# A change to a kernel

A Trainium2 kernel in raw Bass for eight cores. Each change is traced through the code before it is run; then its result is given, and at the end why.

## The inputs

The reference program's inputs, by name, type and shape, before any split over the cores:

~~~text
x: float32 [32, 256, 256]
ctx_1024: float32 [32, 256, 256]
itok_BxS2_4_31999: int32 [32, 256]
ctxb_2048x64: float32 [32, 256, 64]
L0_xattn_A: float32 [64, 64]
L0_xattn_Bmat: float32 [256, 64]
L0_xattn_Cmat: float32 [64, 256]
L0_xattn_W_in: float32 [256, 256]
L0_xattn_b_in: float32 [256]
L0_xattn_W_qkv: float32 [768, 256]
L0_xattn_b_qkv: float32 [768]
L0_xattn_W_o: float32 [256, 256]
L0_xattn_b_o: float32 [256]
L0_xattn_W_prog: float32 [256, 64]
L0_xattn_b_prog: float32 [256]
L0_xattn_g1: float32 [256]
L0_xattn_beta1: float32 [256]
L0_xattn_g2: float32 [256]
L0_xattn_beta2: float32 [256]
~~~

## The kernel

This version passes the check below. Parts that the changes do not touch are left out, as marked.

~~~python
from contextlib import ExitStack
import concourse.bass as bass
from concourse import mybir
F32 = mybir.dt.float32
F32R = mybir.dt.float32r
ALU = mybir.AluOpType
ACT = mybir.ActivationFunctionType
AX = mybir.AxisListType
P = 128
EPS = 1e-5
CORES = 8
def xattn_seq_kernel(nc, x, ctx_in, probs, wkvT, wqT, vectors, pack, rows, wprog, out):
    B, T, H = x.shape
    PR = probs.shape[2]
    S = PR
    HD = 32
    NH = H // HD
    NG = H // P
    NJ = P // HD
    NC = T // P
    SCALE = float(HD) ** -0.5
    TO = P // B
    NK = T // TO
    HV = HD + 1
    NS = 3
    assert TO == 32 and 2 * S == P and pack.shape[1] == 2 * NG * H + NG * S + H + S
    stack = ExitStack()
    with stack:
        def sb(name, shape, dt=F32):
            return stack.enter_context(nc.sbuf_tensor(name, shape, dt))
        def sem(name):
            return stack.enter_context(nc.semaphore(name))
        def sems(name, n):
            return [sem(f"{name}{i}") for i in range(n)]
        ident = sb("ident", [P, P])
        ones = sb("ones", [P, P])
        ones_r = sb("ones_r", [P, P], F32R)
# ... lines 38 to 45 left out
        wprogT = sb("wprogT", [PR, H])
        prob_in = sb("prob_in", [P, B, NC * PR])
        prob_meanT = sb("prob_meanT", [PR, B, TO])
        wu_raw = sb("wu_raw", [P, NG, S])
# ... lines 50 to 57 left out
        aT2 = packed[:, 2 * NG * H + NG * S + H:]
        g1, beta1, bq, bk, bv, g2, beta2, b_in = [vecs[:, i] for i in range(8)]
        x_in = sb("x_in", [P, B, NC, H])
        c_in = sb("c_in", [P, B, NC, H])
        stat1 = sb("stat1", [P, B, 4, 6])
        mv1 = sb("mv1", [P, B, 4, 2])
        rstd1 = sb("rstd1", [P, B, 4])
        xnT = [sb(f"xnT{i}", [P, NG, T]) for i in range(2)]
        cnT = [sb(f"cnT{i}", [P, NG, T]) for i in range(2)]
        qT = [sb(f"qT{i}", [P, NG, T]) for i in range(B)]
        kT = [sb(f"kT{i}", [P, NG, T]) for i in range(B)]
        v_aug = sb("v_aug", [P, B, NC, NH, HV])
        neg_max = sb("neg_max", [P, NG, NC, P])
        neg_maxT = [sb(f"neg_maxT{i}", [P, NG, T], F32R) for i in range(2)]
        probs_exp = [sb(f"probs_exp{i}", [P, NH, NC, T]) for i in range(B)]
        first_max = sb("first_max", [P, NG])
        first_bias = sb("first_bias", [P, NG])
        first_rows = sb("first_rows", [P, NG, T])
        first_probs = sb("first_probs", [P, NG, NC, P])
        resid = sb("resid", [P, NK, H])
        rinv = sb("rinv", [P, NH])
        o_sb = sb("o_sb", [P, NH, HD])
        oT_first = sb("oT_first", [P, NG, P])
        oT = sb("oT", [P, NG, P])
        stat2 = sb("stat2", [P, 6])
        mv2 = sb("mv2", [P, 2])
        nmean2 = sb("nmean2", [P, 1])
        rstd2 = sb("rstd2", [P, 1])
        xn2 = sb("xn2", [P, H])
        xn2T = sb("xn2T", [P, NG, P])
        out_sb = sb("out_sb", [P, 2, H])
        yu = sb("yu", [P, NK, B, TO])
        unit = [stack.enter_context(nc.psum_tensor(f"unit{i}", [P, 4, T], F32)) for i in range(NS)]
        bank = [stack.enter_context(nc.psum_tensor(f"bank{i}", [P, 2, T], F32)) for i in range(2)]
        flat0 = bank[0][:].rearrange("p a b -> p (a b)")
        values_v = flat0[:, 0:NH * HV].rearrange("p (h d) -> p h d", d=HV)
        u_bank = bank[1][S:P, 1, 0:P]
        turn_bank = bank[1][:, 0, :].rearrange("p (g t) -> p g t", g=NG)
        y_bank = [bank[1][:, 1, :]] + [unit[2][:, 2, :]] * (NK - 1)
        z_bank = unit[0][0:S, 0, 0:B]
        out_bank = [unit[1][:, 2 * i, :] for i in range(2)]
        clock_bank = unit[2][P - HD:P, 0:2].rearrange("p a b -> p (a b)")
        consts_pool = sem("consts_pool")
        consts_dve = sem("consts_dve")
        ones_done = sem("ones_done")
        v_ones = sem("v_ones")
        c_loaded = sems("c_loaded", B)
        x_loaded = sems("x_loaded", B)
        vecs_in = sem("vecs_in")
        wkv_in = sem("wkv_in")
        wq_in = sem("wq_in")
        pack_in = sem("pack_in")
        rows_in = sem("rows_in")
        progs_in = sem("progs_in")
        resid_in = sem("resid_in")
        resid_pre = sem("resid_pre")
        c_stat = sems("c_stat", B)
        x_stat = sems("x_stat", B)
        c_moments = sems("c_moments", B)
        x_moments = sems("x_moments", B)
        c_rstd = sems("c_rstd", B)
        x_rstd = sems("x_rstd", B)
        c_normed = sems("c_normed", B)
        x_normed = sems("x_normed", B)
        cT_psum = sem("cT_psum")
        xT_psum = sem("xT_psum")
        k_psum = sem("k_psum")
        q_psum = sem("q_psum")
        v_psum = sem("v_psum")
        turned_psum = sem("turned_psum")
        setup_psum = sem("setup_psum")
        cT_done = sem("cT_done")
        xT_done = sem("xT_done")
        k_done = sem("k_done")
        q_done = sem("q_done")
        v_done = sem("v_done")
        turned_done = sem("turned_done")
        setup_done = sem("setup_done")
        score_psum = sems("score_psum", 2)
        max_done = sem("max_done")
        logit_psum = sems("logit_psum", 2)
        exp_done = sem("exp_done")
        first_psum = sem("first_psum")
# ... lines 141 to 168 left out
        out_done = sem("out_done")
        stored = sems("stored", 2)
        z_ready = sem("z_ready")
        y_ready = sem("y_ready")
        def wait(eng, s, value):
            if value > 0:
                eng.wait_ge(s, value)
# ... lines 176 to 178 left out
        def unit_number(what, s, g, u):
            return 2 * pairs.index((what, s, g)) + u
        def unit_of(what, s, g, u):
            return unit[unit_number(what, s, g, u) % NS]
        singles = [("context", 0), ("x", 0), ("keys", 0), ("queries", 0), ("values", 0), ("context", 1), ("keys", 1), ("x", 1),
                   ("turned", 0), ("queries", 1), ("context", 2), ("values", 1), ("turned", 1), ("x", 2), ("keys", 2),
                   ("context", 3), ("queries", 2), ("turned", 2), ("values", 2), ("x", 3), ("keys", 3), ("turned", 3),
                   ("queries", 3), ("values", 3), ("turned", 4), ("first", 3), ("setup", 0), ("turned", 5),
                   ("first values", 0), ("firstT", 3), ("turned", 6), ("setup", 1), ("turned", 7), ("setup", 2)]
        def bank_number(what, n):
            if (what, n) == ("setup", 2):
                return 1
            return singles.index((what, n)) % 2
        def bank_of(what, n):
            return bank[bank_number(what, n)]
        def bank_before(what, n):
            i = singles.index((what, n))
            same = [one for one in singles[:i] if bank_number(*one) == bank_number(what, n)]
            return same[-1] if same else None
        def single_read(what, n):
            return {"context": (cT_done, n + 1), "x": (xT_done, n + 1), "keys": (k_done, n + 1), "queries": (q_done, n + 1),
                    "values": (v_done, n + 1), "turned": (turned_done, n + 1), "setup": (setup_done, n + 1),
                    "first": (first_exp, 1), "firstT": (firstT_done, 1),
                    "first values": (o_done, 1)}[what]
        last_parts = [(slice(0, H // 2), out_bank[(NK - 1) % 2][:, 0:H // 2]), (slice(H // 2, H), turn_bank[:, 0])]
        block = stack.enter_context(nc.Block())
        @block.sync
        def _(sp):
            def load_c(b):
                sp.dma_start(c_in[:, b], ctx_in[b].rearrange("(c p) h -> p c h", p=P)).then_inc(c_loaded[b], 16)
            def load_x(b):
                sp.dma_start(x_in[:, b], x[b].rearrange("(c p) h -> p c h", p=P)).then_inc(x_loaded[b], 16)
            load_c(0)
            sp.dma_start(vecs[:], vectors).then_inc(vecs_in, 16)
            sp.dma_start(wkv[:], wkvT).then_inc(wkv_in, 16)
            for b in range(1, B):
                load_c(b)
                load_x(b)
            sp.dma_start(packed[:], pack).then_inc(pack_in, 16)
            sp.dma_start(prob_in[:], probs.rearrange("b (p c) s -> p b (c s)", p=P)).then_inc(progs_in, 16)
            sp.dma_start(wprogT[:], wprog).then_inc(progs_in, 16)
            sp.dma_start(row_in[:], rows.unsqueeze(0).broadcast_to([P, 2, H])).then_inc(rows_in, 16)
            for b in range(B):
                sp.dma_start(resid[TO * b:TO * b + TO], x[b].rearrange("(k t) h -> t k h", t=TO)).then_inc(resid_in, 16)
            for k in range(NK):
                sp.wait_ge(out_done, k + 1 + (k == NK - 1))
                sp.dma_start(out[:, TO * k:TO * k + TO], out_sb[:, k % 2]).then_inc(stored[k % 2], 16)
            for n in range(2):
                sp.wait_ge(stored[n], 16 * (NK // 2))
        @block.gpsimd
        def _(pool):
            pool.memset(ident[:], 0.0).then_inc(consts_pool, 1)
            pool.wait_ge(consts_pool, 1)
            pool.affine_select(out=ident[:], in_=ident[:], compare_op=ALU.not_equal, fill=1.0, base=0,
                               pattern=[[-1, P]], channel_multiplier=1).then_inc(consts_pool, 1)
            pool.memset(neg_max[:], 0.0).then_inc(consts_pool, 1)
            pool.wait_ge(consts_dve, 1)
            def deviations(b, first, moments, done):
                pool.wait_ge(moments, 1)
                pool.tensor_tensor(rstd1[:, b, first:first + 2], rstd1[:, b, first:first + 2], minus_half[:], ALU.pow)\
                    .then_inc(done, 1)
            def normalise(src, b, first, rstd, done):
                pool.wait_ge(rstd, 1)
                for c in range(NC):
                    m = first + c
                    last = pool.tensor_scalar(src[:, b, c], src[:, b, c], mv1[:, b, m, 0:1], rstd1[:, b, m:m + 1],
                                              ALU.subtract, ALU.mult)
                last.then_inc(done, 1)
            for b in range(B):
                deviations(b, 2, c_moments[b], c_rstd[b])
                if b == 0:
                    deviations(b, 0, x_moments[b], x_rstd[b])
                if b:
                    normalise(c_in, b, 2, c_rstd[b], c_normed[b])
                    deviations(b, 0, x_moments[b], x_rstd[b])
                    normalise(x_in, b, 0, x_rstd[b], x_normed[b])
            pool.wait_ge(setup_done, 2)
            pool.wait_ge(resid_in, 16 * B)
            for first, last in ((0, 1), (1, NK)):
                pool.tensor_tensor(resid[:, first:last], resid[:, first:last],
                                   bo[:].unsqueeze(1).broadcast_to([P, last - first, H]), ALU.add).then_inc(resid_pre, 1)
            for k in range(NK):
                pool.wait_ge(stats2_done, k + 1)
                pool.tensor_tensor(rstd2[:], rstd2[:], minus_half[:, 0:1], ALU.pow).then_inc(pool_pow2, 1)
                pool.wait_ge(norm2_done, k + 1)
                pool.tensor_tensor(resid[:, k], resid[:, k], mod[:], ALU.add).then_inc(base_done, 1)
        @block.scalar
        def _(act):
            act.dma_start(x_in[:, 0], x[0].rearrange("(c p) h -> p c h", p=P)).then_inc(x_loaded[0], 16)
            act.dma_start(wq[:], wqT).then_inc(wq_in, 16)
            act.wait_ge(consts_dve, 2)
            act.activation(table_seed[:, 0:1], table_seed[:, 1:2], ACT.Exp)
            def context(b):
                act.wait_ge(vecs_in, 16)
                act.wait_ge(cT_psum, b + 1)
                for k in range(NG):
                    last = act.activation(cnT[b % 2][:, k], bank_of("context", b)[:, k], ACT.Identity,
                                          scale=g1[:, k:k + 1], bias=beta1[:, k:k + 1])
                last.then_inc(cT_done, 1)
            def states(b):
                act.wait_ge(xT_psum, b + 1)
                for k in range(NG):
                    last = act.activation(xnT[b % 2][:, k], bank_of("x", b)[:, k], ACT.Identity,
                                          scale=g1[:, k:k + 1], bias=beta1[:, k:k + 1])
                last.then_inc(xT_done, 1)
            def keys(b):
                act.wait_ge(k_psum, b + 1)
                for g in range(NG):
                    last = act.activation(kT[b][:, g], bank_of("keys", b)[:, g], ACT.Identity, bias=bk[:, g:g + 1])
                last.then_inc(k_done, 1)
            def queries(b):
                act.wait_ge(q_psum, b + 1)
                for g in range(NG):
                    last = act.activation(qT[b][:, g], bank_of("queries", b)[:, g], ACT.Identity, bias=bq[:, g:g + 1])
                last.then_inc(q_done, 1)
            def keep_values(b):
                act.wait_ge(v_psum, b + 1)
                act.wait_ge(v_ones, 1)
                for c in range(NC):
                    last = act.activation(v_aug[:, b, c, :, 0:HD],
                                          bank_of("values", b)[:, c].rearrange("p (h d) -> p h d", d=HD), ACT.Identity)
                last.then_inc(v_done, 1)
            def exponentials(s, g, u):
                act.wait_ge(logit_psum[u], 2 * (2 * s + g) + 2)
                act.activation(probs_exp[s][:, NJ * g + 2 * u:NJ * g + 2 * u + 2].rearrange("p j c t -> p (j c) t"),
                               unit_of("logits", s, g, u)[:], ACT.Exp, scale=SCALE).then_inc(exp_done, 1)
            def keep_maxima(s, g):
                act.wait_ge(turned_psum, 2 * s + g + 1)
                act.activation(neg_maxT[s % 2][:, g], bank_of("turned", 2 * s + g)[:, 0], ACT.Identity).then_inc(turned_done, 1)
            def turn_first():
                act.wait_ge(oT_psum, 1)
                act.activation(oT_first[:], turn_bank, ACT.Identity).then_inc(oT_done, 1)
            def setup_input():
                act.wait_ge(setup_psum, 1)
                nat = bank_of("setup", 0)[:, 0, 0:NG * S].rearrange("p (k s) -> p k s", k=NG)
                for k in range(NG):
                    act.activation(wu[:, k], nat[:, k], ACT.Identity, scale=g2[:, k:k + 1])
                act.activation(wu_raw[:], nat, ACT.Identity)
                act.activation(prob_meanT[:], bank_of("setup", 0)[0:PR, 1, 0:B].unsqueeze(2).broadcast_to([PR, B, TO]),
                               ACT.Identity).then_inc(setup_done, 1)
            def first_exponentials():
                act.wait_ge(first_bias_done, 1)
                for g in range(NG):
                    last = act.activation(first_rows[:, g], bank_of("first", B - 1)[:, g], ACT.Exp,
                                          scale=SCALE, bias=first_bias[:, g:g + 1])
                last.then_inc(first_exp, 1)
            def keep_first():
                act.wait_ge(firstT_psum, 1)
                act.activation(first_probs[:].rearrange("p g c t -> p (g c) t"),
                               bank_of("firstT", B - 1)[:].rearrange("p a (c t) -> p (a c) t", t=P), ACT.Identity)\
                    .then_inc(firstT_done, 1)
            context(0)
            keys(0)
            keep_values(0)
            context(1)
            keys(1)
            states(1)
            queries(1)
            exponentials(0, 0, 0)
            context(2)
            keep_values(1)
            exponentials(0, 0, 1)
            states(2)
            keys(2)
            exponentials(0, 1, 0)
            context(3)
            queries(2)
            exponentials(0, 1, 1)
# ... lines 347 to 354 left out
            keep_values(3)
            setup_input()
            first_exponentials()
            exponentials(2, 0, 0)
            exponentials(2, 0, 1)
            keep_first()
            exponentials(2, 1, 0)
            exponentials(2, 1, 1)
            turn_first()
            keep_maxima(3, 0)
            for g in range(NG):
                for u in range(2):
                    exponentials(3, g, u)
            for t in range(1, T):
                act.wait_ge(z_ready, t)
                act.activation(yu[0:S, t // TO, :, t % TO], z_bank, ACT.Silu).then_inc(y_ready, 1)
        @block.vector
        def _(dve):
            dve.memset(minus_half[:], -0.5).then_inc(consts_dve, 1)
            dve.memset(table_seed[:], 0.0).then_inc(consts_dve, 1)
            dve.memset(mean_weight[:], 1.0 / T).then_inc(consts_dve, 1)
            dve.memset(ones[:], 1.0).then_inc(consts_dve, 1)
            dve.memset(v_aug[:, :, :, :, HD:HV], 1.0).then_inc(v_ones, 1)
            dve.memset(yu[0:S, 0, :, 0:1], 0.0).then_inc(y_ready, 1)
            dve.wait_ge(consts_dve, 4)
            dve.tensor_copy(ones_r[:], ones[:]).then_inc(ones_done, 1)
            def statistics(src, b, first, loaded, stat, moments):
                dve.wait_ge(loaded, 16)
                for c in range(NC):
                    ins = dve.bn_stats(stat1[:, b, first + c], src[:, b, c])
                ins.then_inc(stat, 1)
                dve.wait_ge(stat, 1)
                for c in range(NC):
                    ins = dve.bn_aggr(mv1[:, b, first + c], stat1[:, b, first + c])
                ins.then_inc(stat, 1)
                dve.wait_ge(stat, 2)
                dve.tensor_scalar(rstd1[:, b, first:first + 2], mv1[:, b, first:first + 2, 1], EPS, None, ALU.add)\
                    .then_inc(moments, 1)
            def context_statistics(b):
                statistics(c_in, b, 2, c_loaded[b], c_stat[b], c_moments[b])
            def state_statistics(b):
                statistics(x_in, b, 0, x_loaded[b], x_stat[b], x_moments[b])
            def maximum(s, g, u):
                dve.wait_ge(score_psum[u], 2 * (2 * s + g) + 2)
                dve.wait_ge(consts_pool, 3)
                dve.tensor_reduce(neg_max[:, g, :, 2 * HD * u:2 * HD * u + 2 * HD:HD].rearrange("p c j -> p j c"),
                                  unit_of("scores", s, g, u)[:].rearrange("p (j c) t -> p j c t", c=NC),
                                  AX.X, ALU.max, negate=True).then_inc(max_done, 1)
            def keep_maxima(s, g):
                dve.wait_ge(turned_psum, 2 * s + g + 1)
                dve.tensor_copy(neg_maxT[s % 2][:, g], bank_of("turned", 2 * s + g)[:, 0]).then_inc(turned_done, 1)
            def normalise(src, first, rstd, done):
                dve.wait_ge(rstd, 1)
                for c in range(NC):
                    m = first + c
                    last = dve.tensor_scalar(src[:, 0, c], src[:, 0, c], mv1[:, 0, m, 0:1], rstd1[:, 0, m:m + 1],
                                             ALU.subtract, ALU.mult)
                last.then_inc(done, 1)
            context_statistics(0)
            state_statistics(0)
            normalise(c_in, 2, c_rstd[0], c_normed[0])
            normalise(x_in, 0, x_rstd[0], x_normed[0])
            dve.wait_ge(vecs_in, 16)
            dve.wait_ge(xT_psum, 1)
            for k in range(NG):
                last = dve.tensor_scalar(xnT[0][:, k], bank_of("x", 0)[:, k], g1[:, k:k + 1], beta1[:, k:k + 1],
                                         ALU.mult, ALU.add)
            last.then_inc(xT_done, 1)
            context_statistics(1)
            state_statistics(1)
            dve.wait_ge(q_psum, 1)
            for g in range(NG):
                last = dve.tensor_scalar(qT[0][:, g], bank_of("queries", 0)[:, g], bq[:, g:g + 1], None, ALU.add)
            last.then_inc(q_done, 1)
            context_statistics(2)
            def divide_first():
                dve.wait_ge(o_psum, 2)
                dve.reciprocal(rinv[:], values_v[:, :, HD]).then_inc(dve_rinv, 1)
                dve.wait_ge(dve_rinv, 1)
                dve.tensor_tensor(o_sb[:], values_v[:, :, 0:HD], rinv[:].unsqueeze(2).broadcast_to([P, NH, HD]),
                                  ALU.mult).then_inc(o_done, 1)
            def divide(k):
                dve.wait_ge(later_psum, B * k)
                dve.reciprocal(rinv[:], values_v[:, :, HD]).then_inc(later_rinv, 1)
                dve.wait_ge(later_rinv, k)
                dve.tensor_tensor(o_sb[:], values_v[:, :, 0:HD], rinv[:].unsqueeze(2).broadcast_to([P, NH, HD]),
                                  ALU.mult).then_inc(later_o_done, 1)
            def keep_turned(k):
                dve.wait_ge(laterT_psum, NJ * k)
                dve.tensor_copy(oT[:], turn_bank).then_inc(laterT_done, 1)
            def setup_rows():
                dve.wait_ge(rows_in, 16)
                dve.wait_ge(setup_psum, 2)
                dve.tensor_tensor(bo[:], bank_of("setup", 1)[:, 0], row_in[:, 0], ALU.add)
                dve.tensor_tensor(mod[:], bank_of("setup", 1)[:, 1], row_in[:, 1], ALU.add).then_inc(setup_done, 1)
            def setup_shift():
                dve.wait_ge(setup_psum, 3)
                dve.tensor_copy(bu[S:P, :], bank_of("setup", 2)[S:P, 0, 0:1]).then_inc(setup_done, 1)
            def first_maximum():
                dve.wait_ge(first_psum, NJ)
                dve.tensor_reduce(first_max[:], bank_of("first", B - 1)[:], AX.X, ALU.max, negate=True)\
                    .then_inc(first_max_done, 1)
                dve.wait_ge(first_max_done, 1)
                dve.tensor_scalar(first_bias[:], first_max[:], SCALE, None, ALU.mult).then_inc(first_bias_done, 1)
            maximum(0, 0, 0)
            maximum(0, 0, 1)
# ... lines 461 to 488 left out
            def make_rows(k):
                dve.wait_ge(y_psum, B * (k + 1))
                dve.wait_ge(resid_pre, min(k + 1, 2))
                dve.tensor_tensor(resid[:, k], y_bank[k], resid[:, k], ALU.add).then_inc(x1_done, 1)
                dve.wait_ge(x1_done, k + 1)
                dve.bn_stats(stat2[:], resid[:, k]).then_inc(dve_stat2, 1)
                dve.wait_ge(dve_stat2, k + 1)
                dve.bn_aggr(mv2[:], stat2[:]).then_inc(dve_mv2, 1)
                dve.wait_ge(dve_mv2, k + 1)
                dve.tensor_scalar(nmean2[:], mv2[:, 0:1], -1.0, None, ALU.mult)
                dve.tensor_scalar(rstd2[:], mv2[:, 1:2], EPS, None, ALU.add).then_inc(stats2_done, 1)
                dve.wait_ge(pool_pow2, k + 1)
                dve.tensor_scalar(xn2[:], resid[:, k], nmean2[:], rstd2[:], ALU.add, ALU.mult).then_inc(norm2_done, 1)
            def make_input(k):
                dve.wait_ge(x2T_psum, NJ * (k + 1))
                dve.tensor_copy(xn2T[:], turn_bank).then_inc(x2T_done, 1)
                dve.wait_ge(u_psum, 2 * (k + 1))
                dve.tensor_scalar(yu[S:P, k].rearrange("p b t -> p (b t)"), u_bank, bu[S:P, :], None, ALU.add)\
                    .then_inc(u_done, 1)
            def output(k):
                dve.wait_ge(out_psum, B * (k + 1))
                dve.wait_ge(base_done, k + 1)
                wait(dve, stored[k % 2], 16 * (k // 2))
                dve.tensor_tensor(out_sb[:, k % 2], out_bank[k % 2], resid[:, k], ALU.add).then_inc(out_done, 1)
            make_rows(0)
            make_input(0)
# ... lines 515 to 518 left out
                keep_turned(k)
                make_rows(k)
                make_input(k)
                if k < NK - 1:
                    divide(k + 1)
            output(NK - 2)
            k = NK - 1
            dve.wait_ge(base_done, NK)
            dve.wait_ge(stored[k % 2], 16 * (k // 2))
            for n, (cols, src) in enumerate(last_parts):
                dve.wait_ge(out_psum, B * (NK - 1) + n + 1)
                dve.tensor_tensor(out_sb[:, k % 2, cols], src, resid[:, k, cols], ALU.add).then_inc(out_done, 1)
        @block.tensor
        def _(pe):
            def raise_clock(n):
                for _ in range(n):
                    pe.matmul(bank[0][:, 0, 0:P], ident[:], ident[:], start=True, stop=True)
            def take_bank(what, n):
                if bank_before(what, n):
                    pe.wait_ge(*single_read(*bank_before(what, n)))
                return bank_of(what, n)
            def take_units(what, s, g):
                for u in range(2):
                    i = unit_number(what, s, g, u)
                    if i >= NS:
                        before, s1, g1_ = pairs[(i - NS) // 2]
                        pe.wait_ge(max_done if before == "scores" else exp_done, 4 * s1 + 2 * g1_ + (i - NS) % 2 + 1)
            def transposes(src, b, dst):
                for c in range(NC):
                    for k in range(NG):
                        last = pe.transpose(dst[:, k, P * c:P * c + P], src[:, b, c, P * k:P * k + P], ident[:])
                return last
            def context_transposed(b):
                pe.wait_ge(c_normed[b], 1)
                transposes(c_in, b, take_bank("context", b)).then_inc(cT_psum, 1)
            def x_transposed(b):
                pe.wait_ge(x_normed[b], 1)
                transposes(x_in, b, take_bank("x", b)).then_inc(xT_psum, 1)
            def keys(b):
                pe.wait_ge(wkv_in, 16)
                pe.wait_ge(cT_done, b + 1)
                dst = take_bank("keys", b)
                for g in range(NG):
                    for k in range(NG):
                        last = pe.matmul(dst[:, g], wkv[:, k, P * g:P * g + P], cnT[b % 2][:, k],
                                         start=(k == 0), stop=(k == NG - 1))
                last.then_inc(k_psum, 1)
            def queries(b):
                pe.wait_ge(wq_in, 16)
                pe.wait_ge(xT_done, b + 1)
                dst = take_bank("queries", b)
                for g in range(NG):
                    for k in range(NG):
                        last = pe.matmul(dst[:, g], wq[:, k, P * g:P * g + P], xnT[b % 2][:, k],
                                         start=(k == 0), stop=(k == NG - 1))
                last.then_inc(q_psum, 1)
            def project_values(b):
                dst = take_bank("values", b)
                for c in range(NC):
                    for k in range(NG):
                        last = pe.matmul(dst[:, c], cnT[b % 2][:, k, P * c:P * c + P], wkv[:, k, H:2 * H],
                                         start=(k == 0), stop=(k == NG - 1))
                last.then_inc(v_psum, 1)
            def head_rows(j):
                return slice(HD * j, HD * j + HD)
            def scores(s, g):
                pe.wait_ge(k_done, s + 1)
                pe.wait_ge(q_done, s + 1)
                take_units("scores", s, g)
                for c in range(NC):
                    for j in range(NJ):
                        prod = pe.matmul(unit_of("scores", s, g, j // 2)[:, 2 * (j % 2) + c],
                                         qT[s][head_rows(j), g, P * c:P * c + P], kT[s][head_rows(j), g],
                                         start=True, stop=True, tile_position=(HD * j, 0))
                        if c == NC - 1:
                            prod.then_inc(score_psum[j // 2], 1)
            def maxima(s, g):
                pe.wait_ge(max_done, 4 * s + 2 * g + 2)
                dst = take_bank("turned", 2 * s + g)
                for c in range(NC):
                    last = pe.transpose(dst[:, 0, P * c:P * c + P], neg_max[:, g, c], ident[:])
                last.then_inc(turned_psum, 1)
            def logits(s, g):
                pe.wait_ge(turned_done, 2 * s + g + 1)
                pe.wait_ge(ones_done, 1)
                take_units("logits", s, g)
                for c in range(NC):
                    for j in range(NJ):
                        pe.matmul(unit_of("logits", s, g, j // 2)[:, 2 * (j % 2) + c],
                                  kT[s][head_rows(j), g, P * c:P * c + P], qT[s][head_rows(j), g],
                                  start=True, stop=False, tile_position=(HD * j, 0))
                    for j in range(NJ):
                        prod = pe.matmul(unit_of("logits", s, g, j // 2)[:, 2 * (j % 2) + c],
                                         ones_r[head_rows(j)], neg_maxT[s % 2][head_rows(j), g],
                                         start=False, stop=True, tile_position=(HD * j, 0))
                        if c == NC - 1:
                            prod.then_inc(logit_psum[j // 2], 1)
            def setup(n):
                dst = take_bank("setup", n)
                if n == 0:
                    pe.wait_ge(pack_in, 16)
                    for k in range(NG):
                        for m in range(NG):
                            pe.matmul(dst[:, 0, S * k:S * k + S], win_nat[:, m, P * k:P * k + P], bmat[:, m],
                                      start=(m == 0), stop=(m == NG - 1))
                    pe.wait_ge(progs_in, 16 * 2)
                    for b in range(B):
                        for c in range(NC):
                            last = pe.matmul(dst[0:PR, 1, b:b + 1], prob_in[:, b, PR * c:PR * c + PR], mean_weight[:],
                                             start=(c == 0), stop=(c == NC - 1))
                elif n == 1:
                    pe.wait_ge(setup_done, 1)
                    for k in range(NG):
                        pe.matmul(dst[:, 0], bv[:, k:k + 1].broadcast_to([P, P]), woT[:, k],
                                  start=(k == 0), stop=(k == NG - 1))
                    last = pe.matmul(dst[:, 1], prob_meanT[:].rearrange("p b t -> p (b t)"), wprogT[:],
                                     start=True, stop=True)
                else:
                    for k in range(NG):
                        pe.matmul(dst[S:P, 0, 0:1], wu_raw[:, k], beta2[:, k:k + 1], start=(k == 0), stop=False)
                    for m in range(NG):
                        last = pe.matmul(dst[S:P, 0, 0:1], bmat[:, m], b_in[:, m:m + 1], start=False, stop=(m == NG - 1))
                last.then_inc(setup_psum, 1)
            def first_scores():
                e = B - 1
                pe.wait_ge(k_done, e + 1)
                pe.wait_ge(q_done, e + 1)
                dst = take_bank("first", e)
                for g in range(NG):
                    for j in range(NJ):
                        prod = pe.matmul(dst[head_rows(j), g], qT[e][head_rows(j), g, 0:TO], kT[e][head_rows(j), g],
                                         start=True, stop=True, tile_position=(HD * j, HD * j))
                        if g == NG - 1:
                            prod.then_inc(first_psum, 1)
            def first_transposed():
                pe.wait_ge(first_exp, 1)
                dst = take_bank("firstT", B - 1)
                for g in range(NG):
                    for c in range(NC):
                        last = pe.transpose(dst[:, g, P * c:P * c + P], first_rows[:, g, P * c:P * c + P], ident[:])
                last.then_inc(firstT_psum, 1)
            def values_first(first):
                for h in range(NH):
                    g, j = divmod(h, NJ)
                    for c in range(NC):
                        for b in (first, first + 1):
                            if b == B - 1:
                                weights = first_probs[:, g, c, TO * j:TO * j + TO]
                            else:
                                weights = probs_exp[b][:, h, c, 0:TO]
                            last = pe.matmul(values_v[TO * b:TO * b + TO, h], weights, v_aug[:, b, c, h],
                                             start=(c == 0), stop=(c == NC - 1), tile_position=(0, TO * b))
                last.then_inc(o_psum, 1)
            def values(k, b, h, c):
                prod = pe.matmul(values_v[TO * b:TO * b + TO, h], probs_exp[b][:, h, c, TO * k:TO * k + TO],
                                 v_aug[:, b, c, h], start=(c == 0), stop=(c == NC - 1), tile_position=(0, TO * b))
                if h == NH - 1 and c == NC - 1:
                    prod.then_inc(later_psum, 1)
            def two_batches(k, first, heads):
                for h in heads:
                    for c in range(NC):
                        for b in (first, first + 1):
                            values(k, b, h, c)
            def half_head(k, n):
                if n == 0:
                    pe.wait_ge(later_o_done, k - 1)
                for b in range(B):
                    values(k, b, n // NC, n % NC)
            def out_transposed():
                pe.wait_ge(o_done, 1)
                for g in range(NG):
                    last = pe.transpose(turn_bank[:, g], o_sb[:].rearrange("p h d -> p (h d)")[:, P * g:P * g + P],
                                        ident[:])
                last.then_inc(oT_psum, 1)
            def first_project(part):
                cols, g = slice(H // 2 * (part // 2), H // 2 * (part // 2) + H // 2), part % 2
                if part == 0:
                    pe.wait_ge(oT_done, 1)
                prod = pe.matmul(y_bank[0][:, cols], oT_first[:, g], woT[:, g, cols], start=(g == 0), stop=(g == NG - 1))
                if part == 3:
                    prod.then_inc(y_psum, B)
            def first_norm_transposed():
                pe.wait_ge(norm2_done, 1)
                for g in range(NG):
                    last = pe.transpose(turn_bank[:, g], xn2[:, P * g:P * g + P], ident[:])
                last.then_inc(x2T_psum, NJ)
            def scan_input(k, g):
                if g == 0:
                    pe.wait_ge(x2T_done, k + 1)
                for i in range(2):
                    prod = pe.matmul(u_bank[HD * i:HD * i + HD], wu[:, g, HD * i:HD * i + HD], xn2T[:, g],
                                     start=(g == 0), stop=(g == NG - 1), tile_position=(0, S + HD * i))
                    if g == NG - 1:
                        prod.then_inc(u_psum, 1)
            def keep_clock_tiled(columns):
                pe.matmul(clock_bank[:, 0:columns], aT2[:, 0:HD], woT[:, 0, 0:columns], start=True, stop=True,
                          tile_position=(0, P - HD))
            def keep_clock_before(n):
                for _ in range(n):
                    pe.matmul(flat0[0:HD, NH * HV:2 * T], aT2[:, 0:HD], woT[:, 0, 0:2 * T - NH * HV], start=True, stop=True,
                              tile_position=(0, 0))
            def turned(src, g, done):
                for i in range(NJ):
                    at = P * g + HD * i
                    prod = pe.matmul(turn_bank[HD * i:HD * i + HD, g], src[:, at:at + HD], ident[:],
                                     start=True, stop=True, tile_position=(0, HD * i))
                    if g == NG - 1:
                        prod.then_inc(done, 1)
            def o_turned(k, g):
                if g == 0:
                    pe.wait_ge(later_o_done, k)
                    pe.wait_ge(u_done, k)
                turned(o_sb[:].rearrange("p h d -> p (h d)"), g, laterT_psum)
            def norm_turned(k, g):
                if g == 0:
                    pe.wait_ge(norm2_done, k + 1)
                turned(xn2[:], g, x2T_psum)
            def project(k, part):
                n, g = divmod(part, 2)
                if part == 0:
                    pe.wait_ge(laterT_done, k)
                cols = slice(H // 2 * n, H // 2 * n + H // 2)
                for b in range(B):
                    prod = pe.matmul(y_bank[k][TO * b:TO * b + TO, cols], oT[:, g, TO * b:TO * b + TO], woT[:, g, cols],
                                     start=(g == 0), stop=(g == NG - 1), tile_position=(0, TO * b))
                    if part == 3:
                        prod.then_inc(y_psum, 1)
            def output(k, n):
                if n == 0:
                    wait(pe, out_done, k - 1)
                cols = slice(H // 2 * n, H // 2 * n + H // 2)
                for b in range(B):
                    prod = pe.matmul(out_bank[k % 2][TO * b:TO * b + TO, cols], yu[:, k, b], c2[:, cols],
                                     start=True, stop=True, tile_position=(0, TO * b))
                    if n == 1:
                        prod.then_inc(out_psum, 1)
# ... lines 755 to 794 left out
            maxima(2, 1)
            take_bank("first values", 0)
            pe.wait_ge(exp_done, 8)
            pe.wait_ge(v_done, B)
# ... lines 799 to 824 left out
            def values_beside(k, parts):
                for n in parts:
                    half_head(k, n)
                keep_clock_tiled(192 if len(parts) < 2 else 160)
            def beside_step_first(at):
                parts = {10: 0, 13: 1, 18: 2, 19: 3, 20: 4, 21: 5, 22: 6, 23: 7, 24: 8, 25: 9, 28: 10, 31: 11}
# ... lines 831 to 845 left out
                elif at in parts:
                    values_beside(2, [parts[at]])
                else:
                    keep_clock_tiled(240)
            def beside_step_second(at):
# ... lines 851 to 870 left out
                elif at == 31:
                    values_beside(3, [14, 15])
                else:
                    keep_clock_tiled(240)
            def beside_step(k, at):
# ... lines 876 to 892 left out
                elif k < NK - 1 and at in parts:
                    values_beside(k + 1, [parts[at]])
                else:
                    keep_clock_tiled(240)
            for t in range(1, T):
# ... lines 898 to 907 left out
                elif k == 2:
                    beside_step_second(at)
                else:
                    beside_step(k, at)
            pe.wait_ge(out_done, NK - 2)
            pe.wait_ge(y_ready, T)
            for cols, dst in last_parts:
                pe.matmul(dst, yu[:, NK - 1].rearrange("p b t -> p (b t)"), c2[:, cols], start=True, stop=True)\
                    .then_inc(out_psum, 1)
_BATCHED = ["x", "ctx_1024", "ctxb_2048x64"]
def kernel(**inputs):
# ... lines 919 to 922 left out
    given = {name: np.asarray(value) for name, value in inputs.items()}
    w = {name[len("L0_xattn_"):]: value for name, value in given.items() if name.startswith("L0_xattn_")}
    H = w["W_o"].shape[0]
    def halves(a):
        return a.reshape(2, 128, a.shape[1]).transpose(1, 0, 2)
    def column(v):
        return v.reshape(2, 128).T
    shared = {
        "wkvT": halves(w["W_qkv"][H:3 * H].T),
        "wqT": halves(w["W_qkv"][0:H].T),
        "vectors": np.stack([column(v) for v in (w["g1"], w["beta1"], w["b_qkv"][0:H], w["b_qkv"][H:2 * H],
                                                 w["b_qkv"][2 * H:3 * H], w["g2"], w["beta2"], w["b_in"])], axis=1),
        "pack": np.concatenate([halves(w["W_o"].T).reshape(128, -1), halves(w["W_in"]).reshape(128, -1),
# ... lines 936 to 945 left out
        for core in range(CORES):
# ... lines 947 to 949 left out
        for core in range(CORES):
            maps[core][f"in_{name}"] = a
    for name in _BATCHED + list(shared):
        one = maps[0][f"in_{name}"]
        args.append(nc.dram_tensor(f"in_{name}", one.shape, mb.dt.from_np(one.dtype), kind="ExternalInput").ap())
    out = nc.dram_tensor("out_0", (share,) + given["x"].shape[1:], mb.dt.float32, kind="ExternalOutput").ap()
# ... lines 956 to 959 left out
~~~

## The check

Each version is built for the chip and then run in the instruction-level simulator with its race detector on. The run must end, and the outputs must be finite and agree with the reference within bounds. A version can fail by a data race, a semaphore race, a deadlock, NaN or inf, wrong values, a read of memory that it has not written, or a refusal by the build. The simulator fills memory that was never written with NaN and refuses most reads of bytes that still belong to an earlier tile.

## Change 1, to the kernel above

~~~diff
--- before.py
+++ after.py
@@ -102,6 +102,8 @@
         ones_done = sem("ones_done")
         v_ones = sem("v_ones")
         c_loaded = sems("c_loaded", B)
+        c_first = sems("c_first", NC)
+        c_second_half = sem("c_second_half")
         x_loaded = sems("x_loaded", B)
         vecs_in = sem("vecs_in")
         wkv_in = sem("wkv_in")
@@ -208,7 +210,7 @@
                 sp.dma_start(c_in[:, b], ctx_in[b].rearrange("(c p) h -> p c h", p=P)).then_inc(c_loaded[b], 16)
             def load_x(b):
                 sp.dma_start(x_in[:, b], x[b].rearrange("(c p) h -> p c h", p=P)).then_inc(x_loaded[b], 16)
-            load_c(0)
+            sp.dma_start(c_in[:, 0, 0], ctx_in[0, 0:P]).then_inc(c_first[0], 16)
             sp.dma_start(vecs[:], vectors).then_inc(vecs_in, 16)
             sp.dma_start(wkv[:], wkvT).then_inc(wkv_in, 16)
             for b in range(1, B):
@@ -264,6 +266,7 @@
                 pool.tensor_tensor(resid[:, k], resid[:, k], mod[:], ALU.add).then_inc(base_done, 1)
         @block.scalar
         def _(act):
+            act.dma_start(c_in[:, 0, 1], ctx_in[0, P:T]).then_inc(c_first[1], 16)
             act.dma_start(x_in[:, 0], x[0].rearrange("(c p) h -> p c h", p=P)).then_inc(x_loaded[0], 16)
             act.dma_start(wq[:], wqT).then_inc(wq_in, 16)
             act.wait_ge(consts_dve, 2)
@@ -271,7 +274,7 @@
             def context(b):
                 act.wait_ge(vecs_in, 16)
                 act.wait_ge(cT_psum, b + 1)
-                for k in range(NG):
+                for k in range(NG if b else 1):
                     last = act.activation(cnT[b % 2][:, k], bank_of("context", b)[:, k], ACT.Identity,
                                           scale=g1[:, k:k + 1], bias=beta1[:, k:k + 1])
                 last.then_inc(cT_done, 1)
@@ -379,8 +382,8 @@
             dve.wait_ge(consts_dve, 4)
             dve.tensor_copy(ones_r[:], ones[:]).then_inc(ones_done, 1)
             def statistics(src, b, first, loaded, stat, moments):
-                dve.wait_ge(loaded, 16)
                 for c in range(NC):
+                    dve.wait_ge(loaded[c % len(loaded)], 16)
                     ins = dve.bn_stats(stat1[:, b, first + c], src[:, b, c])
                 ins.then_inc(stat, 1)
                 dve.wait_ge(stat, 1)
@@ -391,9 +394,9 @@
                 dve.tensor_scalar(rstd1[:, b, first:first + 2], mv1[:, b, first:first + 2, 1], EPS, None, ALU.add)\
                     .then_inc(moments, 1)
             def context_statistics(b):
-                statistics(c_in, b, 2, c_loaded[b], c_stat[b], c_moments[b])
+                statistics(c_in, b, 2, [c_loaded[b]] if b else c_first, c_stat[b], c_moments[b])
             def state_statistics(b):
-                statistics(x_in, b, 0, x_loaded[b], x_stat[b], x_moments[b])
+                statistics(x_in, b, 0, [x_loaded[b]], x_stat[b], x_moments[b])
             def maximum(s, g, u):
                 dve.wait_ge(score_psum[u], 2 * (2 * s + g) + 2)
                 dve.wait_ge(consts_pool, 3)
@@ -407,14 +410,16 @@
                 dve.wait_ge(rstd, 1)
                 for c in range(NC):
                     m = first + c
-                    last = dve.tensor_scalar(src[:, 0, c], src[:, 0, c], mv1[:, 0, m, 0:1], rstd1[:, 0, m:m + 1],
-                                             ALU.subtract, ALU.mult)
-                last.then_inc(done, 1)
+                    dve.tensor_scalar(src[:, 0, c], src[:, 0, c], mv1[:, 0, m, 0:1], rstd1[:, 0, m:m + 1],
+                                      ALU.subtract, ALU.mult).then_inc(done, 1)
             context_statistics(0)
             state_statistics(0)
             normalise(c_in, 2, c_rstd[0], c_normed[0])
             normalise(x_in, 0, x_rstd[0], x_normed[0])
             dve.wait_ge(vecs_in, 16)
+            dve.wait_ge(cT_psum, 1)
+            dve.tensor_scalar(cnT[0][:, 1], unit[0][:, 0], g1[:, 1:2], beta1[:, 1:2], ALU.mult, ALU.add)\
+                .then_inc(c_second_half, 1)
             dve.wait_ge(xT_psum, 1)
             for k in range(NG):
                 last = dve.tensor_scalar(xnT[0][:, k], bank_of("x", 0)[:, k], g1[:, k:k + 1], beta1[:, k:k + 1],
@@ -543,20 +548,24 @@
                     if i >= NS:
                         before, s1, g1_ = pairs[(i - NS) // 2]
                         pe.wait_ge(max_done if before == "scores" else exp_done, 4 * s1 + 2 * g1_ + (i - NS) % 2 + 1)
-            def transposes(src, b, dst):
+            def transposes(src, b, halves, normed):
                 for c in range(NC):
+                    pe.wait_ge(normed, 1 if b else c + 1)
                     for k in range(NG):
-                        last = pe.transpose(dst[:, k, P * c:P * c + P], src[:, b, c, P * k:P * k + P], ident[:])
+                        last = pe.transpose(halves[k][:, P * c:P * c + P], src[:, b, c, P * k:P * k + P], ident[:])
                 return last
             def context_transposed(b):
-                pe.wait_ge(c_normed[b], 1)
-                transposes(c_in, b, take_bank("context", b)).then_inc(cT_psum, 1)
+                dst = take_bank("context", b)
+                halves = [dst[:, 0], unit[0][:, 0] if b == 0 else dst[:, 1]]
+                transposes(c_in, b, halves, c_normed[b]).then_inc(cT_psum, 1)
             def x_transposed(b):
-                pe.wait_ge(x_normed[b], 1)
-                transposes(x_in, b, take_bank("x", b)).then_inc(xT_psum, 1)
+                dst = take_bank("x", b)
+                transposes(x_in, b, [dst[:, 0], dst[:, 1]], x_normed[b]).then_inc(xT_psum, 1)
             def keys(b):
                 pe.wait_ge(wkv_in, 16)
                 pe.wait_ge(cT_done, b + 1)
+                if b == 0:
+                    pe.wait_ge(c_second_half, 1)
                 dst = take_bank("keys", b)
                 for g in range(NG):
                     for k in range(NG):
~~~

### Trace

1. Hunks in order.
 - Semaphores: adds `c_first` (NC of them) and `c_second_half`.
 - SP: `load_c(0)` becomes a load of `c_in[:, 0, 0]` only, incrementing `c_first[0]`.
 - ACT queue: a DMA into `c_in[:, 0, 1]`, incrementing `c_first[1]`.
 - ACT `context(b)`: batch 0 runs k=0 only, then increments `cT_done`.
 - DVE `statistics`: `loaded` is now a list, with the wait moved inside the c loop; both callers pass lists.
 - DVE `normalise`: increments `done` once per c.
 - DVE main line: waits `cT_psum` 1, reads `unit[0][:, 0]`, writes `cnT[0][:, 1]`, increments `c_second_half`.
 - PE `transposes`: takes a list of halves and a semaphore; batch 0's k=1 half goes to `unit[0][:, 0]`. `keys(0)` gains a wait.

2. Sizes. One PSUM bank holds 512 fp32 per partition. The host's `halves` reshapes to 2x128, so H=256, NG=2, NJ=4, NH=8. `bank` is [P, 2, T] and `unit` is [P, 4, T]. With T=256, NC=2, `bank` fills one 2 KiB bank and `unit` two; 3·2+2 = 8 banks. `unit[0][:, 0]` is the first half of the first bank of `unit[0]`, apart from `bank[0]`. The change allocates no SBUF or PSUM.

3. Do the two loads cover the same rows as before? The old load used `"(c p) h -> p c h"`, so chunk 0 is rows 0..127 and chunk 1 is rows 128..255. `ctx_in[0, 0:P]` is [128, 256] into `c_in[:, 0, 0]`, also [128, 256]; `ctx_in[0, P:T]` goes into chunk 1. Each row is written once. Each DMA has its own semaphore, so 16 on either means that load alone has landed; the Trainium skill's DMA page warns about two transfers sharing one, and that does not occur here.

4. Does anything printed still wait on `c_loaded[0]`, which is now never incremented? Its only reader was `context_statistics(0)`, which now passes `c_first`. For b≥1 it passes `[c_loaded[b]]`, and the SP loop `range(1, B)` still loads those.

5. `statistics` by hand. Batch 0 context: c=0 waits `c_first[0]`≥16, c=1 waits `c_first[1]`≥16. Batch 0 state: the list has length 1, so c%1=0 both times, on `x_loaded[0]`. Batch 3 context: `[c_loaded[3]]` twice. The `stat` increment stays on the last `bn_stats`, and the waits for 1 and 2 are unchanged. ACT issues the second half as its first instruction, ahead of any wait, so DVE cannot be stuck on it.

6. `normalise` counts. `c_normed[0]` and `x_normed[0]` now reach 2, by DVE only. PE waits `1 if b else c + 1`: batch 0 waits 1 then 2; batches 1..3 wait 1 twice, and Pool's `normalise` still increments once after its last chunk. The c=0 transposes read only `src[:, 0, 0]`, which the first increment covers; c=1 reads what the second covers. The DVE write of chunk 1 may overlap PE's read of chunk 0, but the bytes are disjoint. Pool skips normalising batch 0, so nobody else increments these.

7. Transposes for batch 0: c=0,k=0 to `bank[0][:, 0, 0:128]`; c=0,k=1 to `unit[0][:, 0, 0:128]`; c=1 to columns 128..255 of each. `last` is c=1,k=1. Does its `cT_psum` increment cover the `bank[0]` writes as well? The TensorE page states that matmuls start and complete in program order, so it does. All 256 columns of both halves are written before ACT or DVE reads. For later batches, `[dst[:, 0], dst[:, 1]]` gives the old destinations.

8. The DVE operand: `unit[0][:, 0]` is the only PSUM tensor, the output is SBUF fp32 [128, 256], and `g1[:, 1:2]` and `beta1[:, 1:2]` are fp32 [P, 1] pointer scalars of one dtype. `dve.wait_ge(vecs_in, 16)` precedes it. Mult then add equals the ACT Identity with scale and bias. Legal, and the values agree.

9. Can ACT and DVE collide in a bank? ACT's `context(0)` reads `bank[0]` while DVE reads a bank of `unit[0]`; they differ. DVE then reads `bank[1]` for x.

10. Who next writes `unit[0]`? `scores(0, 0)` has unit numbers 0 and 1 if it is first in `pairs`, whose definition is not printed; with i<NS, `take_units` waits on nothing. Could it overwrite the half while DVE reads it? `scores` waits `k_done`≥1, which ACT raises only after `k_psum`≥1, after `keys(0)`, which executed `pe.wait_ge(c_second_half, 1)`. Any score thus follows the DVE read. Logits need `turned_done`, later still. `z_bank`, also in `unit[0]`, belongs to the final scan. Printed warm-up writes go to `bank[0]`, `flat0` or `unit[2]`.

11. Readers of `cnT[0][:, 1]`. `keys(0)` waits `cT_done` for k=0 and `c_second_half` for k=1. `project_values(0)` has no wait of its own, but "values" 0 is index 4, bank 0, preceded there by "keys" 0, so it waits `k_done` 1, which follows `keys(0)`. `context(2)` overwrites `cnT[0]`: ACT waits `cT_psum`≥3. "context" 2 is index 10, bank 0, preceded there by "turned" 0, whose reading lies behind scores 0 and so behind the DVE write. The earlier read by `project_values(0)` is covered by PE order, provided the unprinted call order follows `singles`.

12. Release of `bank[0]`: `keys(0)` takes it on `cT_done` 1. ACT is now the only reader of context 0 there, so the single increment still suffices. `cT_done` still rises once per batch.

13. Deadlock? DVE's new wait on `cT_psum` 1 needs PE's batch 0 transposes, which need `c_normed[0]`=2, issued earlier on DVE, plus the identity from Pool. The x normalisation before that wait needs `x_rstd[0]`, from Pool, which needs `x_moments[0]`, already issued on DVE. PE in `keys(0)` needs `c_second_half`, which needs only `cT_psum` and `vecs_in`. Whether PE runs `x_transposed(0)` before or after `keys(0)`, its inputs come from earlier DVE work. There is no cycle. Moving `take_bank` ahead of the `normed` wait only swaps two waits that both have to be met.

14. `xT_done`: DVE raises 1 later than before. Could ACT's `states(1)` raise it first? "x" 1 is index 7, in `bank[1]`, after context 1 there, whose predecessor is "queries" 0, which needs `xT_done` 1. The order holds.

15. Lines 755 to 794 (the PE call order) and the definition of `pairs` are left out; nothing is assumed beyond the `singles` order. The change adds three semaphores to those printed.

16. Weighing: no fault found. The riskiest new access is the DVE read of `unit[0][:, 0]` beside the unguarded first `scores` write, and `pe.wait_ge(c_second_half, 1)` in `keys(0)` closes it. The forecast is a pass, with the remaining doubt in the unprinted PE order.

Verdict before the run: it passes the check (chance of passing: 92 in 100).

### Result

The version passed the check. It also gave the right result on a Trainium2 chip.

## Why change 1 passed

A near version failed with a data race:

~~~text
PsumBankConflict: PSUM bank conflict (core 0): Activation READ(bank0) and the earlier DVE READ(bank0) both use PSUM bank 6, partitions 0-31, and nothing orders them: the earlier instruction is DVE instruction #22 and engine Activation is only synchronized with DVE instructions through #19.
[cut]
~~~

From that version to this one:

~~~diff
--- before.py
+++ after.py
@@ -419,5 +419,5 @@
             dve.wait_ge(vecs_in, 16)
             dve.wait_ge(cT_psum, 1)
-            dve.tensor_scalar(cnT[0][:, 1], bank_of("context", 0)[:, 1], g1[:, 1:2], beta1[:, 1:2], ALU.mult, ALU.add)\
+            dve.tensor_scalar(cnT[0][:, 1], unit[0][:, 0], g1[:, 1:2], beta1[:, 1:2], ALU.mult, ALU.add)\
                 .then_inc(c_second_half, 1)
             dve.wait_ge(xT_psum, 1)
@@ -549,14 +549,17 @@
                         before, s1, g1_ = pairs[(i - NS) // 2]
                         pe.wait_ge(max_done if before == "scores" else exp_done, 4 * s1 + 2 * g1_ + (i - NS) % 2 + 1)
-            def transposes(src, b, dst, normed):
+            def transposes(src, b, halves, normed):
                 for c in range(NC):
                     pe.wait_ge(normed, 1 if b else c + 1)
                     for k in range(NG):
-                        last = pe.transpose(dst[:, k, P * c:P * c + P], src[:, b, c, P * k:P * k + P], ident[:])
+                        last = pe.transpose(halves[k][:, P * c:P * c + P], src[:, b, c, P * k:P * k + P], ident[:])
                 return last
             def context_transposed(b):
-                transposes(c_in, b, take_bank("context", b), c_normed[b]).then_inc(cT_psum, 1)
+                dst = take_bank("context", b)
+                halves = [dst[:, 0], unit[0][:, 0] if b == 0 else dst[:, 1]]
+                transposes(c_in, b, halves, c_normed[b]).then_inc(cT_psum, 1)
             def x_transposed(b):
-                transposes(x_in, b, take_bank("x", b), x_normed[b]).then_inc(xT_psum, 1)
+                dst = take_bank("x", b)
+                transposes(x_in, b, [dst[:, 0], dst[:, 1]], x_normed[b]).then_inc(xT_psum, 1)
             def keys(b):
                 pe.wait_ge(wkv_in, 16)
~~~

The weak place is batch 0's context, now evacuated by two engines. ACT's `context(0)` reads `bank_of("context", 0)[:, 0]`; DVE takes the other half after the same wait, `cT_psum` 1, and nothing orders the two reads. They must therefore not share a PSUM bank. `halves = [dst[:, 0], unit[0][:, 0] if b == 0 else dst[:, 1]]` ensures that by having PE put the second half in `unit[0]`, and DVE's `tensor_scalar` reads it there.

In the near version DVE read `bank_of("context", 0)[:, 1]`. The message names two reads of `bank0`, in PSUM bank 6, by Activation and DVE. The three `unit` tensors fill banks 0 to 5 if allocation follows code order, so `bank0` is bank 6. Counted without its waits, DVE's instruction #22 is that `tensor_scalar`, and #19 is the second `normalise` of `c_in`, the last one that `cT_psum` 1 follows. The Activation read is therefore `context(0)`'s: ACT's next read of `bank[0]`, in `keys(0)`, comes after `c_second_half`. Disjoint columns did not help.

The deciding rule is in the Trainium skill's PSUM page: two engines on one bank and quadrant collide, reads against reads included. The message applies it per bank and partition range.

Borrowing `unit[0]` is safe because `keys(0)` executes `pe.wait_ge(c_second_half, 1)`, and `scores(0, 0)` cannot start before `k_done` 1.

The trace in hindsight. The forecast was right. Step 9 decided it: it asked whether ACT and DVE collide and found `bank[0]` against a bank of `unit[0]`, which is the line the near version lacked. Step 10 closed the price of that choice, the later overwrite of `unit[0]`, through `c_second_half` and `k_done`. Step 9 argued it in one sentence, and step 16 ranked the overwrite as the riskier access; the near run shows the shared bank did break.

Steps 10 and 11 rested partly on left-out lines, the definition of `pairs` and the PE call order; the pass settles that doubt for this version in the simulator, and the chip gave the right result on its own run.

To carry over. When the evacuation of one PSUM tile is split between ACT and DVE with no order between them, check that the halves lie in different banks, since two reads collide even on disjoint columns. If a half moves to a borrowed bank, check that the bank's next writer waits for its reader.
